# Order of the tail of the attention pass: context transpose moved ahead of the query transpose, and the gate projection split into a context part and a query part

A Trainium2 kernel in raw Bass, reviewed for correctness before it was run.

## The reference

~~~python
import numpy as np
import jax
import jax.numpy as jnp
def _softmax(x, axis=-1):
    return jax.nn.softmax(x, axis=axis)
def _gelu(x):
    return jax.nn.gelu(x, approximate=True)
def _silu(x):
    return jax.nn.silu(x)
def _sigmoid(x):
    return jax.nn.sigmoid(x)
def _layernorm(x, axis=-1, eps=1e-05):
    m = jnp.mean(x, axis=axis, keepdims=True)
    v = jnp.var(x, axis=axis, keepdims=True)
    return (x - m) / jnp.sqrt(v + eps)
def _scatter_add(tgt, idx, src, axis=0):
    return tgt.at[idx].add(src)
def _segment_sum(src, seg, n):
    return jax.ops.segment_sum(src, seg, n)
kernel_name = 'mk_decoder_preln_d1_seqx_r4_4d487b'
def setup_inputs(seed: int=0):
    np.random.seed(seed)
    _w = jnp.asarray
    def _rec_inputs():
        import jax
        import jax.numpy as jnp
        _rk = jax.random.key(seed)
        x = -0.0003929 + 0.9999 * jax.random.normal(jax.random.fold_in(_rk, 1), (8, 256, 256), jnp.float32)
        _lenS = 256 - jax.random.randint(jax.random.fold_in(_rk, 7), (8,), 0, max(1, 256 // 4) + 1, jnp.int32)
        _lenS2 = 256 - jax.random.randint(jax.random.fold_in(_rk, 8), (8,), 0, max(1, 256 // 4) + 1, jnp.int32)
        _ctx_1024P = jax.random.normal(jax.random.fold_in(_rk, 11), (8, 16, 256), jnp.float32)
        _ctx_1024c = jax.random.dirichlet(jax.random.fold_in(_rk, 511), 0.3 * jnp.ones((16,), jnp.float32), (8, 256))
        _ctx_1024t = jnp.einsum('bsk,bkd->bsd', _ctx_1024c, _ctx_1024P)
        _ctx_1024t = _ctx_1024t * jax.lax.rsqrt(jnp.mean(jnp.square(_ctx_1024t)) + 1e-12) * 0.953939
        ctx_1024 = 2.81802e-05 + 1.00001 * (_ctx_1024t + 0.3 * jax.random.normal(jax.random.fold_in(_rk, 611), (8, 256, 256), jnp.float32))
        itok_SxS2_0_2016 = jax.random.randint(jax.random.fold_in(_rk, 12), (256, 256), 0, 2017, jnp.int32)
        return (x, ctx_1024, itok_SxS2_0_2016)
    x, ctx_1024, itok_SxS2_0_2016 = _rec_inputs()
    def _L0_attn_setup():
        import jax, jax.numpy as jnp
        import numpy as np
        H = 16
        key = jax.random.key(seed)
        ks = jax.random.split(key, 7)
        B, L, D, d = (1, 256, 256, 256 // H)
        s = 0.02
        return {'x': jax.random.normal(ks[0], (B, L, D), jnp.float32), 'Wq': jax.random.normal(ks[1], (D, D), jnp.float32) * s, 'Wk': jax.random.normal(ks[2], (D, D), jnp.float32) * s, 'Wv': jax.random.normal(ks[3], (D, D), jnp.float32) * s, 'Wo': jax.random.normal(ks[4], (D, D), jnp.float32) * s, 'gw': jax.random.normal(ks[5], (1, d), jnp.float32) * s, 'sw': jax.random.normal(ks[6], (1, d), jnp.float32) * s}
    _L0_attn_all = _L0_attn_setup()
    _L0_attn_in = {k: v for k, v in _L0_attn_all.items() if k in ('Wq', 'Wk', 'Wv', 'Wo', 'gw', 'sw')}
    del _L0_attn_all
    def _L0_xattn_setup():
        import jax, jax.numpy as jnp
        import numpy as np
        B, S, DIM, NH = (64, 64, 256, 8)
        DH = DIM // NH
        EPS = 1e-06
        LN_EPS = 1e-05
        def _make_hops(n):
            hops = np.zeros((n, n), dtype=np.int64)
            cur = 1
            for i in range(n):
                for j in range(i + 1, n):
                    hops[i, j] = cur
                    hops[j, i] = cur
                    cur += 1
            return (hops, cur)
        def _mlstm_forward(q, k, v, igate_w, igate_b, fgate_w, fgate_b, rpe, ln_w, ln_b, hops):
            Bq, Sq, _ = q.shape
            pos_emb = rpe[hops]
            gate_in = jnp.concatenate([q, k, v], axis=-1)
            ig = gate_in @ igate_w.T + igate_b
            fg = gate_in @ fgate_w.T + fgate_b
            ig = jnp.transpose(ig, (0, 2, 1))
            fg = jnp.transpose(fg, (0, 2, 1))
            qh = q.reshape(Bq, Sq, NH, DH).transpose(0, 2, 1, 3)
            kh = k.reshape(Bq, Sq, NH, DH).transpose(0, 2, 1, 3)
            vh = v.reshape(Bq, Sq, NH, DH).transpose(0, 2, 1, 3)
            log_f = jax.nn.log_sigmoid(fg)
            csum = jnp.cumsum(log_f, axis=-1)
            csum = jnp.concatenate([jnp.zeros((Bq, NH, 1), csum.dtype), csum], axis=-1)
            lfm = csum[:, :, :, None] - csum[:, :, None, :]
            ltr = jnp.tril(jnp.ones((Sq, Sq), dtype=bool))
            log_fg_matrix = jnp.where(ltr, lfm[:, :, 1:, 1:], -jnp.inf)
            log_D = log_fg_matrix + ig[:, :, None, :]
            max_log_D = jnp.max(log_D, axis=-1, keepdims=True)
            D = jnp.exp(log_D - max_log_D)
            k_scaled = kh / np.sqrt(DH).astype(np.float32)
            pe = pos_emb.reshape(Sq, Sq, NH, DH)
            k_hop = jnp.einsum('bhvc,vmhc->bhvm', qh, pe)
            qk = jnp.einsum('bhsd,bhtd->bhst', qh, k_scaled)
            C = (qk + k_hop) * D
            normalizer = jnp.maximum(jnp.abs(jnp.sum(C, axis=-1, keepdims=True)), jnp.exp(-max_log_D))
            Cn = C / (normalizer + EPS)
            h = Cn @ vh
            mu = jnp.mean(h, axis=-1, keepdims=True)
            var = jnp.mean(jnp.square(h - mu), axis=-1, keepdims=True)
            hn = (h - mu) / jnp.sqrt(var + LN_EPS)
            w = (1.0 + ln_w).reshape(NH, DH)
            b = ln_b.reshape(NH, DH)
            hn = hn * w[None, :, None, :] + b[None, :, None, :]
            return hn.transpose(0, 2, 1, 3).reshape(Bq, Sq, DIM)
        key = jax.random.key(seed)
        ks = jax.random.split(key, 8)
        hops_np, curnum = _make_hops(S)
        return {'q': jax.random.normal(ks[0], (B, S, DIM), dtype=jnp.float32), 'k': jax.random.normal(ks[1], (B, S, DIM), dtype=jnp.float32), 'v': jax.random.normal(ks[2], (B, S, DIM), dtype=jnp.float32), 'igate_w': jax.random.normal(ks[3], (NH, 3 * DIM), dtype=jnp.float32) * 0.02, 'igate_b': jax.random.normal(ks[4], (NH,), dtype=jnp.float32) * 0.1, 'fgate_w': jax.random.normal(ks[5], (NH, 3 * DIM), dtype=jnp.float32) * 0.02, 'fgate_b': jnp.linspace(3.0, 6.0, NH, dtype=jnp.float32), 'rpe': jax.random.normal(ks[6], (curnum, DIM), dtype=jnp.float32) * 0.02, 'ln_w': jax.random.normal(ks[7], (DIM,), dtype=jnp.float32) * 0.1, 'ln_b': jnp.zeros((DIM,), dtype=jnp.float32), 'hops': jnp.asarray(hops_np)}
    _L0_xattn_all = _L0_xattn_setup()
    _L0_xattn_in = {k: v for k, v in _L0_xattn_all.items() if k in ('igate_w', 'igate_b', 'fgate_w', 'fgate_b', 'rpe', 'ln_w', 'ln_b')}
    del _L0_xattn_all
    def _L0_ffn_setup():
        import jax, jax.numpy as jnp
        import numpy as np
        B, L, D, I, E, K = (2, 512, 256, 1024, 8, 2)
        LN_EPS = 1e-05
        def _layernorm(x, g, b):
            m = jnp.mean(x, axis=-1, keepdims=True)
            v = jnp.mean(jnp.square(x - m), axis=-1, keepdims=True)
            return (x - m) * jax.lax.rsqrt(v + LN_EPS) * g + b
        key = jax.random.key(seed)
        ks = jax.random.split(key, 4)
        return {'hidden_states': jax.random.normal(ks[0], (B, L, D), dtype=jnp.float32), 'rn_g': jnp.ones((D,), jnp.float32), 'rn_b': jnp.zeros((D,), jnp.float32), 'router_w': jax.random.normal(ks[1], (E, D), jnp.float32) * 0.02, 'router_b': jnp.zeros((E,), jnp.float32), 'ln_g': jnp.ones((E, D), jnp.float32), 'ln_b': jnp.zeros((E, D), jnp.float32), 'w1': jax.random.normal(ks[2], (E, D, I), jnp.float32) * 0.02, 'b1': jnp.zeros((E, I), jnp.float32), 'w2': jax.random.normal(ks[3], (E, I, D), jnp.float32) * 0.02, 'b2': jnp.zeros((E, D), jnp.float32)}
    _L0_ffn_all = _L0_ffn_setup()
    _L0_ffn_in = {k: v for k, v in _L0_ffn_all.items() if k in ('rn_g', 'rn_b', 'router_w', 'router_b', 'ln_g', 'ln_b', 'w1', 'b1', 'w2', 'b2')}
    del _L0_ffn_all
    return {'x': x, 'ctx_1024': ctx_1024, 'itok_SxS2_0_2016': itok_SxS2_0_2016, 'L0_attn_Wq': _L0_attn_in['Wq'], 'L0_attn_Wk': _L0_attn_in['Wk'], 'L0_attn_Wv': _L0_attn_in['Wv'], 'L0_attn_Wo': _L0_attn_in['Wo'], 'L0_attn_gw': _L0_attn_in['gw'], 'L0_attn_sw': _L0_attn_in['sw'], 'L0_xattn_igate_w': _L0_xattn_in['igate_w'], 'L0_xattn_igate_b': _L0_xattn_in['igate_b'], 'L0_xattn_fgate_w': _L0_xattn_in['fgate_w'], 'L0_xattn_fgate_b': _L0_xattn_in['fgate_b'], 'L0_xattn_rpe': _L0_xattn_in['rpe'], 'L0_xattn_ln_w': _L0_xattn_in['ln_w'], 'L0_xattn_ln_b': _L0_xattn_in['ln_b'], 'L0_ffn_rn_g': _L0_ffn_in['rn_g'], 'L0_ffn_rn_b': _L0_ffn_in['rn_b'], 'L0_ffn_router_w': _L0_ffn_in['router_w'], 'L0_ffn_router_b': _L0_ffn_in['router_b'], 'L0_ffn_ln_g': _L0_ffn_in['ln_g'], 'L0_ffn_ln_b': _L0_ffn_in['ln_b'], 'L0_ffn_w1': _L0_ffn_in['w1'], 'L0_ffn_b1': _L0_ffn_in['b1'], 'L0_ffn_w2': _L0_ffn_in['w2'], 'L0_ffn_b2': _L0_ffn_in['b2']}
def reference(x, ctx_1024, itok_SxS2_0_2016, L0_attn_Wq, L0_attn_Wk, L0_attn_Wv, L0_attn_Wo, L0_attn_gw, L0_attn_sw, L0_xattn_igate_w, L0_xattn_igate_b, L0_xattn_fgate_w, L0_xattn_fgate_b, L0_xattn_rpe, L0_xattn_ln_w, L0_xattn_ln_b, L0_ffn_rn_g, L0_ffn_rn_b, L0_ffn_router_w, L0_ffn_router_b, L0_ffn_ln_g, L0_ffn_ln_b, L0_ffn_w1, L0_ffn_b1, L0_ffn_w2, L0_ffn_b2):
    import jax
    import jax.numpy as jnp
    def _L0_attn_ref(x, Wq, Wk, Wv, Wo, gw, sw):
        import jax, jax.numpy as jnp
        import numpy as np
        H = 16
        B, L, D = x.shape
        d = D // H
        Q = (x @ Wq.T).reshape(B, L, H, d)
        K = (x @ Wk.T).reshape(B, L, H, d)
        V = (x @ Wv.T).reshape(B, L, H, d)
        KV = jnp.einsum('blhd,blhe->blhde', K, V)
        g = jax.nn.sigmoid(x.reshape(B, L, H, d) @ gw.T)
        g = jnp.clip(g, 1e-06, None)
        log_c = jnp.clip(jnp.cumsum(jnp.log(g), axis=1), -30.0, 30.0)
        Gc = (jnp.exp(log_c) + 1e-06)[..., None]
        R = jax.nn.silu(K @ sw.T)[..., None]
        S = jnp.cumsum(KV * R / Gc, axis=1) * Gc
        out = jnp.einsum('blhd,blhde->blhe', Q, S).reshape(B, L, D)
        return out @ Wo.T
    def _L0_xattn_ref(q, k, v, igate_w, igate_b, fgate_w, fgate_b, rpe, ln_w, ln_b, hops):
        import jax, jax.numpy as jnp
        import numpy as np
        B, S, DIM, NH = (64, 64, 256, 8)
        DH = DIM // NH
        EPS = 1e-06
        LN_EPS = 1e-05
        def _make_hops(n):
            hops = np.zeros((n, n), dtype=np.int64)
            cur = 1
            for i in range(n):
                for j in range(i + 1, n):
                    hops[i, j] = cur
                    hops[j, i] = cur
                    cur += 1
            return (hops, cur)
        def _mlstm_forward(q, k, v, igate_w, igate_b, fgate_w, fgate_b, rpe, ln_w, ln_b, hops):
            Bq, Sq, _ = q.shape
            pos_emb = rpe[hops]
            gate_in = jnp.concatenate([q, k, v], axis=-1)
            ig = gate_in @ igate_w.T + igate_b
            fg = gate_in @ fgate_w.T + fgate_b
            ig = jnp.transpose(ig, (0, 2, 1))
            fg = jnp.transpose(fg, (0, 2, 1))
            qh = q.reshape(Bq, Sq, NH, DH).transpose(0, 2, 1, 3)
            kh = k.reshape(Bq, Sq, NH, DH).transpose(0, 2, 1, 3)
            vh = v.reshape(Bq, Sq, NH, DH).transpose(0, 2, 1, 3)
            log_f = jax.nn.log_sigmoid(fg)
            csum = jnp.cumsum(log_f, axis=-1)
            csum = jnp.concatenate([jnp.zeros((Bq, NH, 1), csum.dtype), csum], axis=-1)
            lfm = csum[:, :, :, None] - csum[:, :, None, :]
            ltr = jnp.tril(jnp.ones((Sq, Sq), dtype=bool))
            log_fg_matrix = jnp.where(ltr, lfm[:, :, 1:, 1:], -jnp.inf)
            log_D = log_fg_matrix + ig[:, :, None, :]
            max_log_D = jnp.max(log_D, axis=-1, keepdims=True)
            D = jnp.exp(log_D - max_log_D)
            k_scaled = kh / np.sqrt(DH).astype(np.float32)
            pe = pos_emb.reshape(Sq, Sq, NH, DH)
            k_hop = jnp.einsum('bhvc,vmhc->bhvm', qh, pe)
            qk = jnp.einsum('bhsd,bhtd->bhst', qh, k_scaled)
            C = (qk + k_hop) * D
            normalizer = jnp.maximum(jnp.abs(jnp.sum(C, axis=-1, keepdims=True)), jnp.exp(-max_log_D))
            Cn = C / (normalizer + EPS)
            h = Cn @ vh
            mu = jnp.mean(h, axis=-1, keepdims=True)
            var = jnp.mean(jnp.square(h - mu), axis=-1, keepdims=True)
            hn = (h - mu) / jnp.sqrt(var + LN_EPS)
            w = (1.0 + ln_w).reshape(NH, DH)
            b = ln_b.reshape(NH, DH)
            hn = hn * w[None, :, None, :] + b[None, :, None, :]
            return hn.transpose(0, 2, 1, 3).reshape(Bq, Sq, DIM)
        return _mlstm_forward(q, k, v, igate_w, igate_b, fgate_w, fgate_b, rpe, ln_w, ln_b, hops)
    def _L0_ffn_ref(hidden_states, rn_g, rn_b, router_w, router_b, ln_g, ln_b, w1, b1, w2, b2):
        import jax, jax.numpy as jnp
        import numpy as np
        B, L, D, I, E, K = (2, 512, 256, 1024, 8, 2)
        LN_EPS = 1e-05
        def _layernorm(x, g, b):
            m = jnp.mean(x, axis=-1, keepdims=True)
            v = jnp.mean(jnp.square(x - m), axis=-1, keepdims=True)
            return (x - m) * jax.lax.rsqrt(v + LN_EPS) * g + b
        normed = _layernorm(hidden_states, rn_g, rn_b)
        logits = (jnp.einsum('bld,ed->ble', normed, router_w) + router_b).astype(jnp.float32)
        top_w, top_idx = jax.lax.top_k(logits, K)
        top_w = jax.nn.softmax(top_w, axis=-1).astype(hidden_states.dtype)
        onehot = jax.nn.one_hot(top_idx, E, dtype=top_w.dtype)
        combine = jnp.einsum('blke,blk->ble', onehot, top_w)
        out = jnp.zeros_like(hidden_states)
        for e in range(E):
            h = _layernorm(hidden_states, ln_g[e], ln_b[e])
            h = jax.nn.gelu(jnp.einsum('bld,di->bli', h, w1[e]) + b1[e], approximate=False)
            h = jnp.einsum('bli,id->bld', h, w2[e]) + b2[e]
            out = out + combine[..., e:e + 1] * h
        return out
    x = x + _L0_attn_ref(_layernorm(x, axis=-1), L0_attn_Wq, L0_attn_Wk, L0_attn_Wv, L0_attn_Wo, L0_attn_gw, L0_attn_sw)
    x = x + _L0_xattn_ref(_layernorm(x, axis=-1), ctx_1024, ctx_1024, L0_xattn_igate_w, L0_xattn_igate_b, L0_xattn_fgate_w, L0_xattn_fgate_b, L0_xattn_rpe, L0_xattn_ln_w, L0_xattn_ln_b, itok_SxS2_0_2016)
    x = x + _L0_ffn_ref(_layernorm(x, axis=-1), L0_ffn_rn_g, L0_ffn_rn_b, L0_ffn_router_w, L0_ffn_router_b, L0_ffn_ln_g, L0_ffn_ln_b, L0_ffn_w1, L0_ffn_b1, L0_ffn_w2, L0_ffn_b2)
    return x
_drawn_inputs = setup_inputs
def setup_inputs(seed=0):
    import zlib
    import numpy as np
    out = dict(_drawn_inputs(seed))
    spreads = {'L0_xattn_ln_b': (0.0, 0.1),
     'L0_ffn_rn_g': (1.0, 0.2),
     'L0_ffn_rn_b': (0.0, 0.1),
     'L0_ffn_router_b': (0.0, 0.1),
     'L0_ffn_ln_g': (1.0, 0.2),
     'L0_ffn_ln_b': (0.0, 0.1),
     'L0_ffn_b1': (0.0, 0.1),
     'L0_ffn_b2': (0.0, 0.1)}
    factors = {}
    for name, (base, spread) in spreads.items():
        noise = np.random.default_rng([zlib.crc32(name.encode()), seed]).standard_normal(out[name].shape)
        drawn = base * np.exp(spread * noise) if base else spread * noise
        out[name] = jnp.asarray(drawn.astype(out[name].dtype))
    for name, factor in factors.items():
        out[name] = (out[name] * factor).astype(out[name].dtype)
    return out
~~~

## The kernel before

This version passed the check below.

Parts that the change does not touch are left out, as marked.

~~~python
from contextlib import ExitStack
import numpy as np
import concourse.bass as bass
from concourse import mybir
from concourse.bass import ds
F32 = mybir.dt.float32
I32 = mybir.dt.int32
ALU = mybir.AluOpType
ACT = mybir.ActivationFunctionType
AX = mybir.AxisListType.X
P = 128
B, S, D = 8, 256, 256
T = B * S // P
HA, DA = 16, 16
HX, DX = 8, 32
E, I = 8, 1024
KC = D // P
HC = HA // KC
XC = HX // KC
LN_EPS = 1e-5
MLSTM_EPS = 1e-6
C_ID, C_TRI, C_TRIREV, C_ONE, C_BLK = 0, 128, 256, 384, 512
C_HM16, C_HM32, C_IOTA = 640, 648, 652
C_TOK, C_CNT, C_TILE, C_RESET, C_PAD, C_W = 660, 676, 692, 732, 860, 869
NT = 2 * B * S // P + E * (P - 1) // P
ROW = D + 1 + E
NBLK = 257
GRP = 8
NPRE = 64
NRING = 24
NFIRST = 6
NMIX = P // GRP
U_W = 17400
NGS = (NPRE + NRING) // GRP
# ... lines 35 to 68 left out
def build(nc, x_d, ctx_d, ctxr_d, idx_d, cst_d, wqT_d, wkT_d, wvT_d, woT_d, wk_d, gw_d, sw_d, wg_d, gb_d,
          rpe_d, lnw_d, lnb_d, rng_d, rnb_d, rw_d, rb_d, lg_d, lb_d, w1_d, b1_d, w2_d, b2_d, out_d):
    ctx = ExitStack()
    with ctx:
        phase = ExitStack()
        held = []
        def sem(name):
            h = phase.enter_context(nc.semaphore(name))
# ... lines 77 to 92 left out
        def sb(name, shape, dt=F32):
            return ctx.enter_context(nc.sbuf_tensor(name, shape, dt))
# ... lines 95 to 102 left out
        X = sb("X", [P, T, D])
        QT = sb("QT", [P, KC, B, S])
        KH = sb("KH", [P, (NBLK + 1) * HX * B])
        RING = sb("RING", [P, NRING * D])
        U = sb("U", [P, U_W])
        eps_ap = sb("eps", [P, 2])
        pad_v = sb("pad_v", [P, 8])
        PET = sb("PET", [P, 3, 512])
        GT = sb("GT", [P, 2, 2, HX, B])
        hopi = sb("hopi", [P, NBLK], I32)
        EX = sb("EX", [P, 2, HX * B])
        AT = sb("AT", [P, 2, HX * B])
        psum = [ctx.enter_context(nc.psum_tensor(f"ps{k}", [P, 512], F32)) for k in range(8)]
        slots = sb("slots", [P, 2 * T], I32)
        tile_e = sb("tile_e", [P, NT], I32)
        m_dram = nc.dram_tensor("run_max", [HX * B, S], F32).ap()
        rows_dram = nc.dram_tensor("slot_rows", [NT * P, ROW], F32).ap()
# ... lines 120 to 139 left out
        def passes(eng, step):
            with eng.Fori(0, B // 2 - 1) as i:
                step(i, False)
            step(B // 2 - 1, True)
        cu = Carve(U, U_W)
        ce = Carve(PET[:, :, :].rearrange("p a b -> p (a b)"), 3 * 512)
        wqT, wkT, woT = cu(KC, D), cu(KC, D), cu(KC, D)
        wvx = cu(KC, D + 2 * HA)
        wg6 = cu(6, 2 * HX)
        gbias = cu(2 * HX)
        gwc, swc, swb = cu(1), cu(1), cu(HC)
        xna = [ce(2, D) for _ in range(2)]
        xn = [cu(2, D) for _ in range(2)]
        xnT = [cu(KC, S) for _ in range(2)]
        qT = [cu(KC, S) for _ in range(2)]
        kT = [cu(KC, S) for _ in range(2)]
        ktok = [xn[u][:, 0, :] for u in range(2)]
        v2 = [[cu(HA, 2 * DA), cu(HA, 2 * DA)], [cu(HA, 2 * DA), ce(HA, 2 * DA)]]
        vx = [cu(2, D + 2 * HA) for _ in range(2)]
        am = [cu(2, 4, P) for _ in range(2)]
        sm = [cu(KC, P) for _ in range(2)]
        qblk = [cu(2, HC, P) for _ in range(2)]
        gcT = [qblk[u][:, 0, 0:4, :].rearrange("p a b -> p (a b)").rearrange("p (k s) -> p k s", k=KC)
               for u in range(2)]
        lgx = [qblk[u][:, 0, 4:8, :].rearrange("p a b -> p (a b)").rearrange("p (c h e) -> p c h e", c=2, e=DA)
               for u in range(2)]
        cx = [cu(2, D) for _ in range(2)]
        st = [cu(2, 6) for _ in range(2)]
        mv = [cu(2, 2) for _ in range(2)]
        rstd = [cu(2) for _ in range(2)]
        eg = [cu(2, 2 * HA) for _ in range(2)]
        lgg = [cu(2, HA) for _ in range(2)]
        gc = [cu(2, HA) for _ in range(2)]
        coef = [cu(2, HA) for _ in range(2)]
        wkN = qblk[0][:, 0, 0:4, :].rearrange("p a (b c) -> p (a b c)", b=1).rearrange("p (k n) -> p k n", k=KC)
        sp_on = ctx.enter_context(nc.semaphore("sp_on"))
        gat = [ctx.enter_context(nc.semaphore(f"gathered{k}")) for k in range(NGS)]
        ld_idx, ld_cst, ld_x, ld_w = sem("ld_idx"), sem("ld_cst"), sem("ld_x"), sem("ld_w")
        w_ready, w_full = sem("w_ready"), sem("w_full")
        ch_v, ch_a = sem("ch_v"), sem("ch_a")
        mv_r, rstd_r, xn_r = sems("mv_r"), sems("rstd_r"), sems("xn_r")
        mv2_r, rstd2_r, q_r = sems("mv2_r"), sems("rstd2_r"), sems("q_r")
        eg_r, g_r, lg_r, gc_r, vp_r = sems("eg_r"), sems("g_r"), sems("lg_r"), sems("gc_r"), sems("vp_r")
        qb_r, av_d, att_r, cx_r, gct_r, lgx_r = sems("qb_r"), sems("av_d"), sems("att_r"), sems("cx_r"), sems("gct_r"), sems("lgx_r")
        T_full, T_cp, P_full, P_cp = sems("T_full"), sems("T_cp"), sems("P_full"), sems("P_cp")
        S_full, S_cp = sems("S_full"), sems("S_cp")
        TU, PU, SU = 3, 10, 8
        T_XN, T_Q, T_CX = range(TU)
        P_QT, P_KT, P_V0, P_V1, P_KTOK, P_CUM, P_STATE, P_GCT, P_OUT, P_GATE = range(PU)
        def rows_of(n):
            if n < NFIRST or NFIRST + NRING <= n < NPRE + NRING:
                k = n if n < NFIRST else n - NRING
                return KH[:, k * D:(k + 1) * D]
            k = (n - NFIRST if n < NPRE else n - NPRE - NRING) % NRING
            return RING[:, k * D:(k + 1) * D]
        def packed(v):
            return v.rearrange("p (a s) e -> p a (s e)", s=2).rearrange("p a (s e) -> p a s e", e=DA)[:, :, 0:4:3, :]
        def gather(pool, n):
            dst = rows_of(n)
            pool.indirect_dma_start(out=dst, out_offset=None, in_=rpe_d,
                                    in_offset=bass.IndirectOffsetOnAxis(ap=hopi[:, n:n + 1], axis=0)) \
                .then_inc(gat[n // GRP % NGS], 16)
        with nc.Block() as block:
            @block.sync
            def _(sp):
                sp.dma_start(hopi[:, :], idx_d).then_inc(ld_idx, 16)
                prime(sp, T_cp, P_cp, S_cp, att_r)
                sp.dma_start(X[:, 0:4], x_d[0:2].rearrange("b (c p) d -> p (b c) d", p=P)).then_inc(ld_x, 16)
                sp.dma_start(cst[:, :], cst_d).then_inc(ld_cst, 16)
                for dst, src in ((wqT, wqT_d), (wkT, wkT_d), (wvx[:, :, 0:D], wvT_d), (woT, woT_d), (wkN, wk_d)):
                    sp.dma_start(dst, src.rearrange("(k p) n -> p k n", p=P)).then_inc(ld_w, 16)
                sp.dma_start(wg6, wg_d.rearrange("(k p) n -> p k n", p=P)).then_inc(ld_w, 16)
                sp.dma_start(gbias, gb_d.partition_broadcast(P)).then_inc(ld_w, 16)
                sp.dma_start(gwc, gw_d).then_inc(ld_w, 16)
                sp.dma_start(swc, sw_d).then_inc(ld_w, 16)
                sp.dma_start(X[:, 4:T], x_d[2:B].rearrange("b (c p) d -> p (b c) d", p=P)).then_inc(ld_x, 16)
                with sp.Fori(0, B // 2) as i:
                    for u in range(2):
                        sp.wait_ge(T_cp[u], TU * i + 1)
                        sp.sem_inc(sp_on, 1)
                        sp.dma_start(cx[u], ctx_d[ds(2 * i + u, 1)].rearrange("o (c p) d -> p (o c) d", p=P)) \
                            .then_inc(cx_r[u], 16)
            @block.gpsimd
            def _(pool):
# ... lines 224 to 227 left out
            def _(pe):
# ... lines 229 to 231 left out
                for k in range(KC):
                    for o in range(KC):
                        mm = pe.matmul(bank(0, 512)[:, k * HA + o * HC:k * HA + (o + 1) * HC],
                                       wkN[:, o, k * P:(k + 1) * P], swb, start=True, stop=True)
                mm.then_inc(w_full, 1)
                pe.wait_ge(w_ready, 2)
                def turn(dst, src, last_sem):
                    for k in range(KC):
                        for c in range(2):
                            mm = pe.transpose(dst[:, k, c * P:(c + 1) * P], src[:, c, k * P:(k + 1) * P], ident)
                    mm.then_inc(last_sem, 1)
                with pe.Fori(0, B // 2) as i:
                    def t_xn(u):
                        pe.wait_ge(xn_r[u], i + 1)
                        pe.wait_ge(T_cp[u], TU * i + T_XN + 1)
                        turn(bank(4 * u, KC, S), xna[u], T_full[u])
                    def p_feat(u, w, use):
                        pe.wait_ge(T_cp[u], TU * i + T_XN + 1 + 1)
                        pe.wait_ge(P_cp[u], PU * i + use + 1)
                        o = bank(4 * u + 1, KC, S)
                        for j in range(KC):
                            for k in range(KC):
                                mm = pe.matmul(o[:, j, :], w[:, k, j * P:(j + 1) * P], xnT[u][:, k, :],
                                               start=(k == 0), stop=(k == KC - 1))
                        mm.then_inc(P_full[u], 1)
                    def p_tok(u, w, n, c, use):
                        pe.wait_ge(P_cp[u], PU * i + use + 1)
                        for k in range(KC):
                            mm = pe.matmul(bank(4 * u + 1, n), xnT[u][:, k, c * P:(c + 1) * P], w[:, k, 0:n],
                                           start=(k == 0), stop=(k == KC - 1))
                        mm.then_inc(P_full[u], 1)
                    def cum(u):
                        pe.wait_ge(lg_r[u], i + 1)
                        pe.wait_ge(P_cp[u], PU * i + P_CUM + 1)
                        o = bank(4 * u + 1, 2, HA)
                        pe.matmul(o[:, 0, :], tri, lgg[u][:, 0, :], start=True, stop=True)
                        pe.matmul(o[:, 1, :], ones, lgg[u][:, 0, :], start=True, stop=False)
                        pe.matmul(o[:, 1, :], tri, lgg[u][:, 1, :], start=False, stop=True).then_inc(P_full[u], 1)
                    def state(u):
                        pe.wait_ge(vp_r[u], i + 1)
                        pe.wait_ge(P_cp[u], PU * i + P_STATE + 1)
                        o = bank(4 * u + 1, KC, P)
                        for j in range(KC):
                            mm = pe.matmul(o[:, j, :], ktok[u][:, j * P:(j + 1) * P],
                                           packed(v2[u][0])[:, j * XC:(j + 1) * XC],
                                           start=True, stop=True)
                        mm.then_inc(P_full[u], 1)
                    def score(u, n):
                        c, j, half = n // 4, n // 2 % 2, n % 2
                        pe.wait_ge(qb_r[u], 4 * i + n // 2 + 1)
                        if n == 0:
                            pe.wait_ge(P_cp[u], PU * i + P_KT + 1 + 1)
                        pe.wait_ge(S_cp[u], SU * i + n + 1)
                        pe.matmul(bank(4 * u + 2, 512), kT[u][:, j, c * P:(c + 1) * P],
                                  qblk[u][:, n // 2 % 2, half:HC:2, :],
                                  start=True, stop=True).then_inc(S_full[u], 1)
                    def values(u, n):
                        c, j, half = n // 4, n // 2 % 2, n % 2
                        if n == 0:
                            pe.wait_ge(att_r[u], i + 1)
                        o = bank(4 * u + 3, KC, S)[:, j, c * P:(c + 1) * P]
                        if c == 1 and half == 0:
                            if j == 0:
                                pe.wait_ge(P_cp[u], PU * i + P_STATE + 1 + 1)
                            pe.matmul(o, sm[u][:, j, :], qT[u][:, j, P:S], start=True, stop=False, skip_group_check=True)
                        pe.wait_ge(S_cp[u], SU * i + n + 1 + 1)
                        for hh in range(4):
                            mm = pe.matmul(o[32 * hh:32 * hh + 32], v2[u][c][:, j * HC + 2 * hh + half, :],
                                           am[u][:, n % 2, hh, :], start=(c == 0 and half == 0), stop=(half == 1),
                                           skip_group_check=True)
                        mm.then_inc(av_d[u], 1)
                    def gates_feat(u):
                        pe.wait_ge(P_cp[u], PU * i + P_GCT + 1)
                        pe.wait_ge(lgx_r[u], i + 1)
                        o = bank(4 * u + 1, KC, S)
                        for j in range(KC):
                            lx = [lgx[u][:, c, j * HC:(j + 1) * HC].rearrange("p h e -> p (h e)") for c in range(2)]
                            pe.matmul(o[:, j, 0:P], lx[0], tri, start=True, stop=True)
                            pe.matmul(o[:, j, P:S], lx[0], ones, start=True, stop=False)
                            mm = pe.matmul(o[:, j, P:S], lx[1], tri, start=False, stop=True)
                        mm.then_inc(P_full[u], 1)
                    def p_out(u):
                        pe.wait_ge(att_r[u], i + 1 + 1)
                        pe.wait_ge(P_cp[u], PU * i + P_OUT + 1)
                        for c in range(2):
                            for k in range(KC):
                                mm = pe.matmul(bank(4 * u + 1, 2, D)[:, c, :], xnT[u][:, k, c * P:(c + 1) * P],
                                               woT[:, k, :], start=(k == 0), stop=(k == KC - 1))
                        mm.then_inc(P_full[u], 1)
                    def t_q(u):
                        pe.wait_ge(q_r[u], i + 1)
                        pe.wait_ge(T_cp[u], TU * i + T_Q + 1)
                        turn(bank(4 * u, KC, S), xn[u], T_full[u])
                    def t_cx(u):
                        pe.wait_ge(cx_r[u], 16 * i + 16)
                        pe.wait_ge(T_cp[u], TU * i + T_CX + 1)
                        turn(bank(4 * u, KC, S), cx[u], T_full[u])
                    def gates(u):
                        pe.wait_ge(T_cp[u], TU * i + T_CX + 1 + 1)
                        pe.wait_ge(P_cp[u], PU * i + P_GATE + 1)
                        o = bank(4 * u + 1, 2, 2 * HX)
                        for c in range(2):
                            for k in range(4):
                                src = qT[u] if k < 2 else kT[u]
                                mm = pe.matmul(o[:, c, :], src[:, k % 2, c * P:(c + 1) * P], wg6[:, k, :],
                                               start=(k == 0), stop=(k == 3))
                        mm.then_inc(P_full[u], 1)
                    def both(f, *a):
                        for u in range(2):
                            f(u, *a)
                    both(t_xn)
                    both(p_feat, wqT, P_QT)
                    both(p_feat, wkT, P_KT)
                    both(p_tok, wvx, D + 2 * HA, 0, P_V0)
                    both(p_tok, wvx, D + 2 * HA, 1, P_V1)
                    both(p_tok, wkT, D, 0, P_KTOK)
                    both(score, 0)
                    both(cum)
                    both(state)
                    for n in range(1, SU):
                        both(score, n)
                        both(values, n - 1)
                    both(gates_feat)
                    both(values, SU - 1)
                    both(p_out)
                    both(t_q)
                    both(t_cx)
                    both(gates)
            @block.scalar
            def _(act):
                act.preload_act_table_set("natural_log_exp_and_others")
                def rs(i, u, ready, done, link):
                    act.wait_ge(ready[u], i + 1)
                    link(nc.scalar.activation(rstd[u], mv[u][:, :, 1], ACT.Ln, bias=eps_ap[:, 0:1]))
                    nc.scalar.activation(rstd[u], rstd[u], ACT.Exp, scale=-0.5).then_inc(done[u], 1)
                HEAD, CHAIN = 2, 4
                link = Chain(act, ch_a)
                for u in range(2):
                    rs(0, u, mv_r, rstd_r, link)
                def step(i, last):
                    link = Chain(act, ch_a, HEAD + i * CHAIN)
                    def t_copy(u, dsts, use):
                        act.wait_ge(T_full[u], TU * i + use + 1)
                        for dst in dsts:
                            ins = nc.scalar.activation(dst, bank(4 * u, KC, S), ACT.Copy)
                        ins.then_inc(T_cp[u], 1)
                    def p_copy(u, dst, shape, use):
                        act.wait_ge(P_full[u], PU * i + use + 1)
                        nc.scalar.activation(dst, bank(4 * u + 1, *shape), ACT.Copy).then_inc(P_cp[u], 1)
                    for u in range(2):
                        t_copy(u, [xnT[u]], T_XN)
                    for u in range(2):
                        p_copy(u, qT[u], (KC, S), P_QT)
                    for u in range(2):
                        p_copy(u, kT[u], (KC, S), P_KT)
                    for c in range(2):
                        for u in range(2):
                            p_copy(u, vx[u][:, c, :], (D + 2 * HA,), P_V0 + c)
                    for u in range(2):
                        act.wait_ge(P_cp[u], PU * i + P_V1 + 1 + 1)
                        nc.scalar.activation(eg[u], vx[u][:, :, D:D + 2 * HA], ACT.Exp, scale=-1.0).then_inc(eg_r[u], 1)
                    for u in range(2):
                        p_copy(u, ktok[u], (D,), P_KTOK)
                    for u in range(2):
                        act.wait_ge(g_r[u], i + 1)
                        nc.scalar.activation(lgg[u], coef[u], ACT.Ln).then_inc(lg_r[u], 1)
                    for u in range(2):
                        act.wait_ge(P_cp[u], PU * i + P_CUM + 1 + 1)
                        nc.scalar.activation(gc[u], gc[u], ACT.Exp).then_inc(gc_r[u], 1)
                    if not last:
                        for u in range(2):
                            rs(i + 1, u, mv_r, rstd_r, link)
                    for u in range(2):
                        act.wait_ge(S_full[u], SU * i + 6)
                        nc.scalar.activation(lgx[u], lgg[u].unsqueeze(3).to_broadcast([P, 2, HA, DA]), ACT.Copy)                             .then_inc(lgx_r[u], 1)
                    for u in range(2):
                        act.wait_ge(P_cp[u], PU * i + P_GCT + 1 + 1)
                        nc.scalar.activation(gcT[u], gcT[u], ACT.Exp).then_inc(gct_r[u], 1)
                    for u in range(2):
                        rs(i, u, mv2_r, rstd2_r, link)
                    for u in range(2):
                        t_copy(u, [QT[:, :, ds(2 * i + u, 1), :].squeeze(2) if not last else QT[:, :, 2 * i + u, :], qT[u]], T_Q)
                    for u in range(2):
                        t_copy(u, [kT[u]], T_CX)
                    assert last or link.n == CHAIN
                passes(act, step)
            @block.vector
            def _(dve):
                dve.wait_ge(ld_cst, 16)
                dve.wait_ge(ld_w, 16 * 9)
                nc.vector.memset(eps_ap[:, 0:1], LN_EPS)
                nc.vector.memset(eps_ap[:, 1:2], LN_EPS ** 2)
                nc.vector.memset(wvx[:, :, D:D + 2 * HA], 0.0).then_inc(ch_v, 1)
                nc.vector.tensor_scalar(swb, hm16, swc, None, ALU.mult).then_inc(w_ready, 1)
                nc.vector.tensor_tensor(wg6[:, 2:4, :], wg6[:, 2:4, :], wg6[:, 4:6, :], ALU.add)
                dve.wait_ge(ch_v, 1)
                for k in range(KC):
                    nc.vector.tensor_scalar(wvx[:, k, D + k * HC:D + (k + 1) * HC], hm16, gwc, None, ALU.mult)
                dve.wait_ge(w_full, 1)
                nc.vector.tensor_copy(wvx[:, :, D + HA:D + 2 * HA], bank(0, KC, HA)).then_inc(w_ready, 1)
                def spacer():
                    nc.vector.memset(pad_v[:, pads[0] % 8:pads[0] % 8 + 1], 0.0)
                    pads[0] += 1
                pads = [0]
                for u in range(2):
                    for c in range(2):
                        ins = nc.vector.memset(v2[u][c], 0.0)
                def stats(i, u, done, link):
                    t0 = 4 * i + 2 * u
                    spacer()
                    for c in range(2):
                        ins = nc.vector.bn_stats(st[u][:, c, :], X[:, ds(t0 + c, 1)].rearrange("p o d -> p (o d)"))
                    link(ins)
                    spacer()
                    for c in range(2):
                        ins = nc.vector.bn_aggr(mv[u][:, c, :], st[u][:, c, :])
                    ins.then_inc(done[u], 1)
                def norm(i, u, dst, ready, done):
                    dve.wait_ge(ready[u], i + 1)
                    t0 = 4 * i + 2 * u
# ... lines 452 to 462 left out
                HEAD, CHAIN = 3, 16
                def step(i, last):
                    link = Chain(dve, ch_v, HEAD + i * CHAIN)
                    def blocks(u, m):
                        c, j = m // 2, m % 2
                        if m == 0:
                            dve.wait_ge(P_cp[u], PU * i + P_QT + 1 + 1)
                        if m >= 2:
                            dve.wait_ge(S_full[u], SU * i + 2 * (m - 2) + 2)
                        q = qT[u][:, j, c * P:(c + 1) * P].unsqueeze(1).to_broadcast([P, HC, P])
                        nc.vector.tensor_tensor(qblk[u][:, m % 2], q, hm16.unsqueeze(2).to_broadcast([P, HC, P]),
                                                ALU.mult).then_inc(qb_r[u], 1)
# ... lines 475 to 491 left out
                    for u in range(2):
                        dve.wait_ge(P_full[u], PU * i + P_CUM + 1)
                        ins = nc.vector.tensor_scalar(gc[u], bank(4 * u + 1, 2, HA), -30.0, 30.0, ALU.max, ALU.min)
                        ins.then_inc(P_cp[u], 1)
                        dve.wait_ge(lg_r[u], i + 1)
                        link(nc.vector.tensor_tensor(coef[u], vx[u][:, :, D + HA:D + 2 * HA], eg[u][:, :, HA:2 * HA],
# ... lines 498 to 509 left out
                    for n in range(1, SU):
# ... lines 511 to 513 left out
                        for u in range(2):
                            masked(u, n)
                        if n == 3 and not last:
                            for u in range(2):
                                stats(i + 1, u, mv_r, link)
                        if n == 5 and not last:
                            for u in range(2):
                                norm(i + 1, u, xna, rstd_r, xn_r)
                        if n == 1:
                            for u in range(2):
                                dve.wait_ge(P_full[u], PU * i + P_STATE + 1)
                                ins = nc.vector.tensor_tensor(sm[u], bank(4 * u + 1, KC, P),
                                                              blkm.unsqueeze(1).to_broadcast([P, KC, P]), ALU.mult)
                                ins.then_inc(P_cp[u], 1)
                    for u in range(2):
                        dve.wait_ge(P_full[u], PU * i + P_GCT + 1)
                        nc.vector.tensor_scalar(gcT[u], bank(4 * u + 1, KC, S), -30.0, 30.0, ALU.max, ALU.min) \
                            .then_inc(P_cp[u], 1)
                    for u in range(2):
                        dve.wait_ge(gct_r[u], i + 1)
# ... lines 534 to 536 left out
                    for u in range(2):
                        dve.wait_ge(P_full[u], PU * i + P_OUT + 1)
                        xt = X[:, ds(4 * i + 2 * u, 2), :]
                        nc.vector.tensor_tensor(xt, bank(4 * u + 1, 2, D), xt, ALU.add).then_inc(P_cp[u], 1)
                        dve.wait_ge(P_cp[u], PU * i + P_OUT + 1 + 1)
                    for u in range(2):
                        stats(i, u, mv2_r, link)
                    for u in range(2):
                        norm(i, u, xn, rstd2_r, q_r)
                    for u in range(2):
                        dve.wait_ge(P_full[u], PU * i + P_GATE + 1)
                        for c in range(2):
                            o = GT[:, c, :, :, ds(2 * i + u, 1)].rearrange("p g h o -> p (g h) o")
                            ins = nc.vector.tensor_tensor(o, bank(4 * u + 1, 2, 2 * HX)[:, c, :].unsqueeze(2),
                                                          gbias.unsqueeze(2), ALU.add)
                        ins.then_inc(P_cp[u], 1)
                    assert last or link.n == CHAIN, link.n
                passes(dve, step)
        next_phase()
        QBLK = U[:, 0:KC * XC * B * S].rearrange("p (j h b s) -> p j h b s", j=KC, h=XC, b=B)
# ... lines 557 to 560 left out
        NPAIR = (NBLK + 1) // 2
        NGRP = (NBLK + GRP - 1) // GRP
# ... lines 563 to 594 left out
        def copies(copy, wait, e):
            for q in range(NPAIR + 4):
                if q < NPAIR and q % 2 == e:
                    turn_copy(copy, wait, q)
                g = (q - 6) // 4
                if q >= 6 and q % 4 == 2 and g < NGRP - 1 and (1 if g < NMIX else g % 2) == e:
                    group_copy(copy, wait, g)
            if (NGRP - 1) % 2 == e:
                group_copy(copy, wait, NGRP - 1)
        with nc.Block() as block:
# ... lines 605 to 610 left out
            def _(pool):
                for n in range(NPRE + NRING, NBLK):
                    last = n - NRING if n >= NPRE + 2 * NRING else n - NPRE - NRING + NFIRST
                    pool.wait_ge(turned, last // 2 + 1)
                    gather(pool, n)
            @block.tensor
            def _(pe):
                def turn(q):
# ... lines 619 to 624 left out
                    for n in tiles(q):
                        src = rows_of(n)
                        for j in range(KC):
                            mm = pe.transpose(o[:, n % 2, j, :], src[:, j * P:(j + 1) * P], ident)
                    mm.then_inc(turned, 1)
                def products(q):
                    pe.wait_ge(pet_r[q % 2], q // 2 + 1)
                    g = 2 * q // GRP
                    if 2 * q % GRP == 0 and g >= 2:
                        pe.wait_ge(kh_cp[g % 2], g // 2)
                    pet = PET[:, q % 3, :].rearrange("p (n j m) -> p n j m", n=2, j=KC)
                    for n in tiles(q):
                        for j in range(KC):
                            if g < NMIX:
                                o = mixed(g)[n % GRP // 4].rearrange("p n (j h b) s -> p n j h b s", j=KC, h=XC)[:, n % 4, j]
                                if n == 0:
                                    rhs = QBLK[:, j, :, :, S - 1:S].to_broadcast([P, XC, B, 2])
                                else:
                                    rhs = QBLK[:, j, :, :, n - 1:S - n + 1:S - 2 * n]
                            else:
                                o = bank(4 + 2 * (g % 2), GRP, KC, XC, B)[:, n % GRP, j]
                                rhs = QBLK[:, j, :, :, n - 1]
                            mm = pe.matmul(o, pet[:, n % 2, j, :], rhs, start=True, stop=True, skip_group_check=True)
                    mm.then_inc(prod, 1)
                for q in range(NPAIR + 2):
# ... lines 650 to 669 left out
        R = HX * B
# ... lines 671 to 720 left out
        NVX = DX + 1
# ... lines 722 to 739 left out
        AU, BU = 4, 3
        with nc.Block() as block:
# ... lines 742 to 803 left out
            def _(pe):
# ... lines 805 to 812 left out
                def score(i, u, m):
                    j, q, b = m // 3, m % 3, ds(2 * i + u, 1)
                    if m % 2 == 0:
                        pe.wait_ge(A_cp[u], AU * i + m // 2 + 1 + 1)
                    else:
                        pe.wait_ge(A_cp[u], AU * i + 1 + 1)
                        pe.wait_ge(B_cp[u], BU * i + m // 2 + 1)
                    o = bank(4 * u + m % 2, 512)
                    if q < 2:
                        rhs = QBLK[:, j, 2 * q:2 * q + 2, b, :].rearrange("p h o s -> p h (o s)")
                        lhs = mk[u][:, j, 0:P]
                    else:
                        rhs = QBLK[:, j, :, b, P:S].rearrange("p h o s -> p h (o s)")
                        lhs = mk[u][:, j, P:S]
                    pe.matmul(o, lhs, rhs, start=True, stop=True).then_inc((B_full if m % 2 else A_full)[u], 1)
                def values(i, u, j):
                    pe.wait_ge(c_r[j], 3 * (2 * i + u) + 3)
# ... lines 830 to 832 left out
                    for hh in range(XC):
                        h = j * XC + hh
                        for c in range(2):
                            o = bank(4 * u + 2 + c, HX, NVX)[:, h, :]
                            mm = pe.matmul(o, Dm[j][:, hh, c * P:(c + 1) * P], v1[u][:, 0, h, :],
                                           start=True, stop=(c == 0), skip_group_check=True)
                        mm = pe.matmul(o, Dm[j][:, hh, S:S + P], v1[u][:, 1, h, :],
                                       start=False, stop=True, skip_group_check=True)
                    mm.then_inc(pv_r[j], 1)
                keys(0, 0)
# ... lines 843 to 866 left out
            def _(act):
# ... lines 868 to 894 left out
                HEAD, STEP = link.n, 6
# ... lines 896 to 911 left out
            def _(dve):
                def weights(i, u, m):
                    j, q = m // 3, m % 3
                    b = ds(2 * i + u, 1)
                    cpd = (B_cp if m % 2 else A_cp)[u]
                    dve.wait_ge((B_full if m % 2 else A_full)[u], (BU if m % 2 else AU) * i + m // 2 + 3 - 2 * (m % 2))
                    if q < 2:
                        kh = KHv[:, 1:S + 1, j * XC + 2 * q:j * XC + 2 * q + 2, b].rearrange("p s h o -> p h (s o)")
                        n, w, d = 2, S, Dm[j][:, 2 * q:2 * q + 2, 0:S]
                    else:
                        kh = KHv[:, 0:P, j * XC:(j + 1) * XC, b].rearrange("p s h o -> p h (s o)")
                        n, w, d = XC, P, Dm[j][:, :, S:S + P]
# ... lines 924 to 927 left out
                    if q == 2:
                        nc.vector.tensor_tensor(tt[:, :, ::-1], sc[:, :, ::-1], kh, ALU.add).then_inc(cpd, 1)
                    else:
                        nc.vector.tensor_tensor(tt, sc, kh, ALU.add).then_inc(cpd, 1)
                    dve.wait_ge(cpd, (BU if m % 2 else AU) * i + m // 2 + 3 - m % 2)
                    if q == 0:
                        dve.wait_ge(dec_r[j], 2 * i + u + 1)
# ... lines 935 to 969 left out
                STEP = 18
# ... lines 971 to 989 left out
        ZR = RING[:, 0:T * ROW].rearrange("p (t w) -> p t w", w=ROW)
        combT = QT[:, 0, :, :].rearrange("p b s -> p (b s)")
        FS = 4
# ... lines 993 to 1001 left out
        OH = [cl(T, E) for _ in range(2)]
# ... lines 1003 to 1013 left out
        with nc.Block() as block:
# ... lines 1015 to 1040 left out
            def _(pe):
# ... lines 1042 to 1061 left out
                pe.wait_ge(f_pk, 1)
                pe.matmul(bank(0, T * E), tri, picked.rearrange("p t e -> p (t e)"), start=True, stop=True)
                pe.matmul(bank(1, T * E), ones, picked.rearrange("p t e -> p (t e)"), start=True, stop=True).then_inc(f_ps, 1)
                pe.wait_ge(f_cb, 1)
                pe.wait_ge(f_ld, 16)
# ... lines 1067 to 1071 left out
                for t in range(T):
                    mm = pe.matmul(bank(t // 2, 2, D)[:, t % 2], combT[0:E, t * P:(t + 1) * P], b2s[0:E],
                                   start=True, stop=True)
                mm.then_inc(f_bb, 1)
            @block.scalar
# ... lines 1077 to 1094 left out
            def _(dve):
# ... lines 1096 to 1106 left out
                FCHAIN = FS
# ... lines 1108 to 1136 left out
                def wide(a):
                    return a.unsqueeze(2).to_broadcast([P, T, E])
                src = LG
                for k, m in enumerate((M1, M2)):
                    link(nc.vector.tensor_reduce(out=m, in_=src, op=ALU.max, axis=AX))
                    link(nc.vector.tensor_tensor(EQ, src, wide(m), ALU.is_ge))
                    link(nc.vector.tensor_tensor(EQ, EQ, iota, ALU.mult))
                    link(nc.vector.tensor_reduce(out=IX, in_=EQ, op=ALU.min, axis=AX))
                    link(nc.vector.tensor_tensor(OH[k], iota, wide(IX), ALU.is_equal))
                    if k == 0:
                        link(nc.vector.tensor_scalar(LG2, OH[0], -3.0e38, None, ALU.mult))
                        link(nc.vector.tensor_tensor(LG2, LG2, LG, ALU.add))
                        src = LG2
                nc.vector.tensor_tensor(picked, OH[0], OH[1], ALU.add).then_inc(f_pk, 1)
                nc.vector.tensor_tensor(M2, M2, M1, ALU.subtract).then_inc(f_df, 1)
# ... lines 1152 to 1185 left out
        NI = I // P
# ... lines 1187 to 1335 left out
def kernel(**inputs):
# ... lines 1337 to 1340 left out
    arrays = {
# ... lines 1342 to 1344 left out
        "wk": v["L0_attn_Wk"], "gw": np.tile(v["L0_attn_gw"].reshape(DA, 1), (HC, 1)),
        "sw": np.tile(v["L0_attn_sw"].reshape(DA, 1), (HC, 1)), "wg": wg,
# ... lines 1347 to 1357 left out
    args = [nc.dram_tensor(k, a.shape, mybir.dt.from_np(a.dtype), kind="ExternalInput").ap() for k, a in arrays.items()]
    out = nc.dram_tensor("out", (B * S + P, D), F32, kind="ExternalOutput").ap()
# ... lines 1360 to 1362 left out
~~~

## The change

At the end of each trip the tensor engine would otherwise wait for the second layer norm before it can transpose the new queries. The context transpose and the half of the gate projection that needs only the context do not depend on that norm, so they now run first and fill the wait. The gate matmuls are split into `gates(u, 0)` over `kT` and `gates(u, 1)` over `qT`, which accumulate into one PSUM tile and signal `P_full` once. The scalar engine evacuates `T_CX` before `T_Q` to match, and the use numbers are swapped.

~~~diff
--- before.py
+++ after.py
@@ -183,9 +183,9 @@
         qb_r, av_d, att_r, cx_r, gct_r, lgx_r = sems("qb_r"), sems("av_d"), sems("att_r"), sems("cx_r"), sems("gct_r"), sems("lgx_r")
         T_full, T_cp, P_full, P_cp = sems("T_full"), sems("T_cp"), sems("P_full"), sems("P_cp")
         S_full, S_cp = sems("S_full"), sems("S_cp")
         TU, PU, SU = 3, 10, 8
-        T_XN, T_Q, T_CX = range(TU)
+        T_XN, T_CX, T_Q = range(TU)
         P_QT, P_KT, P_V0, P_V1, P_KTOK, P_CUM, P_STATE, P_GCT, P_OUT, P_GATE = range(PU)
         def rows_of(n):
             if n < NFIRST or NFIRST + NRING <= n < NPRE + NRING:
                 k = n if n < NFIRST else n - NRING
@@ -325,18 +325,23 @@
                     def t_cx(u):
                         pe.wait_ge(cx_r[u], 16 * i + 16)
                         pe.wait_ge(T_cp[u], TU * i + T_CX + 1)
                         turn(bank(4 * u, KC, S), cx[u], T_full[u])
-                    def gates(u):
-                        pe.wait_ge(T_cp[u], TU * i + T_CX + 1 + 1)
-                        pe.wait_ge(P_cp[u], PU * i + P_GATE + 1)
+                    def gates(u, part):
+                        src = (kT, qT)[part][u]
+                        if part == 0:
+                            pe.wait_ge(T_cp[u], TU * i + T_CX + 1 + 1)
+                            pe.wait_ge(P_cp[u], PU * i + P_GATE + 1)
+                        else:
+                            pe.wait_ge(T_cp[u], TU * i + T_Q + 1 + 1)
                         o = bank(4 * u + 1, 2, 2 * HX)
                         for c in range(2):
-                            for k in range(4):
-                                src = qT[u] if k < 2 else kT[u]
-                                mm = pe.matmul(o[:, c, :], src[:, k % 2, c * P:(c + 1) * P], wg6[:, k, :],
-                                               start=(k == 0), stop=(k == 3))
-                        mm.then_inc(P_full[u], 1)
+                            for k in range(KC):
+                                mm = pe.matmul(o[:, c, :], src[:, k, c * P:(c + 1) * P], wg6[:, 2 * (1 - part) + k, :],
+                                               start=(part == 0 and k == 0), stop=(part == 1 and k == KC - 1),
+                                               skip_group_check=True)
+                        if part == 1:
+                            mm.then_inc(P_full[u], 1)
                     def both(f, *a):
                         for u in range(2):
                             f(u, *a)
                     both(t_xn)
@@ -353,11 +358,12 @@
                         both(values, n - 1)
                     both(gates_feat)
                     both(values, SU - 1)
                     both(p_out)
+                    both(t_cx)
+                    both(gates, 0)
                     both(t_q)
-                    both(t_cx)
-                    both(gates)
+                    both(gates, 1)
             @block.scalar
             def _(act):
                 act.preload_act_table_set("natural_log_exp_and_others")
                 def rs(i, u, ready, done, link):
@@ -407,13 +413,13 @@
                     for u in range(2):
                         act.wait_ge(P_cp[u], PU * i + P_GCT + 1 + 1)
                         nc.scalar.activation(gcT[u], gcT[u], ACT.Exp).then_inc(gct_r[u], 1)
                     for u in range(2):
+                        t_copy(u, [kT[u]], T_CX)
+                    for u in range(2):
                         rs(i, u, mv2_r, rstd2_r, link)
                     for u in range(2):
                         t_copy(u, [QT[:, :, ds(2 * i + u, 1), :].squeeze(2) if not last else QT[:, :, 2 * i + u, :], qT[u]], T_Q)
-                    for u in range(2):
-                        t_copy(u, [kT[u]], T_CX)
                     assert last or link.n == CHAIN
                 passes(act, step)
             @block.vector
             def _(dve):
~~~

## The check

The check is the build for the chip, then a run in the instruction-level simulator with its race detector on. The run must end, and the outputs must be finite and agree with the reference within bounds. The ways it can end:

A. it passes
B. a data race: two accesses to the same memory (SBUF, PSUM or DRAM) that nothing orders, a PSUM bank conflict among them
C. a semaphore race: a wait that different increments can meet, or an increment or clear that is not ordered with a wait and can change what the wait sees
D. deadlock or hang: instructions wait on each other for ever, whether the build finds the cycle, the simulator stops, or the run times out
E. NaN or inf turns up in an output or on the way
F. wrong values: finite, but they differ from the reference by more than the check allows
G. a read of memory that was never written or still holds another tile's data, or an access out of bounds
H. the build refuses the kernel: no space, an operand or instruction that the hardware rules do not allow, or a check of the builder such as low-precision accumulation
I. the chip stops the program with an error

## The review, before the run

**PSUM accumulation in `gates`: least trusted.** The tile is `o = bank(4 * u + 1, 2, 2 * HX)`. `o[:, 0, :]` is columns 0–15 and `o[:, 1, :]` is columns 16–31 of one 2 KiB bank, over the same 128 partitions. The old code ran all four `k` for c=0 before c=1 began, so only one group was open at a time. The new code leaves both open between the parts. The order for one `u` is:

1. Part 0, c=0, k=0: `start` is true. The bank's bits are cleared, columns 0–15 are written and their bits are set.
2. Part 0, c=0, k=1: adds. Columns 0–15 hold the whole context term.
3. Part 0, c=1, k=0: `start=(part == 0 and k == 0)` is true again. This clears the bits of the whole bank, columns 0–15 included, then sets 16–31. The data stays.
4. Part 0, c=1, k=1: adds into 16–31.
5. Part 1, c=0, k=0: `start` is false, but the bits of columns 0–15 are clear, so it overwrites. The context term is lost.
6. Part 1, c=0, k=1: adds the second query chunk.
7. Part 1, c=1: the bits are set, so both chunks add correctly.

The Trainium skill's page "PSUM — Partial Sum Buffer" states this rule: a starting matmul clears the bits of the entire bank on the quadrants it writes, and a later non-starting matmul of another open group then overwrites without an error. The simulator follows the written bits. `skip_group_check=True`, new on this call, silences the check that would object to two open groups. The other matmuls that pass this flag, such as `values`, finish each group before the next start in the same bank and quadrant.

**Size of the damage.** For every batch, tokens 0–127 get input and forget gates of q·W + bias only. The missing term is ctx·(Wk+Wv). With weights of 0.02, two summed, 256 features and ctx near unit scale, its spread is about 0.02·√2·16 ≈ 0.45. The query term's spread is about 0.32. The gates enter `exp`, so key weights shift by tens of percent, and the per-head norm keeps the result at order one. Expert choice can move too. Everything stays finite, but the error is far above rounding.

**T semaphores: safe.** With one priming increment and `TU = 3`, PE waits `T_cp` at 3i+1 (XN), 3i+2 (CX) and 3i+3 (Q). ACT waits `T_full` at 3i+1, 3i+2 and 3i+3 in the same order. The next trip's XN needs 3i+4, which is the Q copy.

**P semaphores: safe.** Only part 1 increments `P_full`, so there are still ten per trip. Part 0 waits `P_cp` ≥ 10i+10, which includes DVE's read of the `P_OUT` bank. Nothing else uses bank 4u+1 between the parts.

**Deadlock: none found.** PE runs p_out, t_cx, gates 0, t_q, gates 1. ACT runs the gcT Exp, the CX copy, `rs`, then the Q copy. The CX copy needs only `cx_r` and earlier work. `t_q` needs `q_r`, which needs `rstd2_r` after the CX copy. No edge points backwards.

**`kT` overwritten earlier: safe.** Its visible readers, the scores, precede `t_cx` on PE, and ACT waits on `t_cx`'s increment. Part 0 waits for 3i+3, after the CX copy.

**`qT`: safe.** The Q copy follows `t_q`, which follows the state matmul and, through `q_r`, DVE's block reads. Part 1 waits `T_cp` ≥ 3i+4.

**`cx` reload: safe.** SP waits `T_cp` ≥ 3i+1, now the last Q copy, which is later than the CX copy it needs.

**Weights: safe.** `2 * (1 - part) + k` gives rows 2, 3 for context (already Wk+Wv) and 0, 1 for queries.

**Chain counts: safe.** `rs` still links four times per step; `t_copy` does not link.

Chances: A 4%, B 2%, C 1%, D 2%, E 1%, F 87%, G 1%, H 2%, I 0%.

Forecast: F.

## The result

The version gave wrong values.

~~~text
output 0 (8, 256, 256): relative error 1.166e-01 (under 2e-2 is asked for); farthest at (3, 10, 52): -0.8306304812431335 for 1.7046771049499512
~~~

## The repair

A later version passed the same check. Against the failing version:

~~~diff
--- before.py
+++ after.py
@@ -331,19 +331,19 @@
                         if part == 0:
                             pe.wait_ge(T_cp[u], TU * i + T_CX + 1 + 1)
                             pe.wait_ge(P_cp[u], PU * i + P_GATE + 1)
                         else:
                             pe.wait_ge(T_cp[u], TU * i + T_Q + 1 + 1)
                         o = bank(4 * u + 1, 2, 2 * HX)
                         for c in range(2):
                             for k in range(KC):
                                 mm = pe.matmul(o[:, c, :], src[:, k, c * P:(c + 1) * P], wg6[:, 2 * (1 - part) + k, :],
-                                               start=(part == 0 and k == 0), stop=(part == 1 and k == KC - 1),
+                                               start=(part == 0 and c == 0 and k == 0), stop=(part == 1 and k == KC - 1),
                                                skip_group_check=True)
                         if part == 1:
                             mm.then_inc(P_full[u], 1)
                     def both(f, *a):
                         for u in range(2):
                             f(u, *a)
                     both(t_xn)
                     both(p_feat, wqT, P_QT)
                     both(p_feat, wkT, P_KT)
~~~

## Why

**The fault.** The cause is the start flag in `gates`: `start=(part == 0 and k == 0)`. It does not name `c`, so it is true twice in part 0, once for c=0 and once for c=1. Both outputs are slices of one tile, `o = bank(4 * u + 1, 2, 2 * HX)`. `o[:, 0, :]` is columns 0–15 and `o[:, 1, :]` is columns 16–31 of the same bank, over the same 128 partitions.

By the Trainium skill's page "PSUM — Partial Sum Buffer", a starting matmul clears the written-bits of the whole bank on the quadrants it touches and leaves the data. A matmul without start adds where the bit is set and overwrites where it is clear. For one `u` the order is:

1. Part 0, c=0, k=0 starts: the bits of the bank are cleared, and columns 0–15 are written and marked.
2. Part 0, c=0, k=1 adds. Columns 0–15 now hold the full context term.
3. Part 0, c=1, k=0 starts again: the marks of columns 0–15 go, their data stays, and columns 16–31 are marked.
4. Part 0, c=1, k=1 adds.
5. Part 1, c=0, k=0 has no start. Its columns are unmarked, so it overwrites and the context term is lost.
6. Part 1, c=0, k=1 adds. Part 1, c=1 finds its marks set and adds correctly.

The earlier version ran all four `k` of c=0 before c=1 started, so the second start cleared the marks of a group already complete, which harmed nothing. Splitting the sum into two parts left the c=0 group open across the c=1 start.

**To the message.** In every batch the gates of tokens 0–127 lack ctx·(Wk+Wv), with a spread of about 0.02·√2·16 ≈ 0.45. The input gate enters `exp`, so key weights are wrong. Later tokens are hit too, since they read those keys and the running sum of forget gates. The result is finite and wrong: a relative error of 1.166e-01 where under 2e-2 is asked. The farthest element is at token 10 of batch 3, inside the first half.

**The repair.** One line changes, to `start=(part == 0 and c == 0 and k == 0)`. The single start still clears the whole bank. The first c=1 matmul then finds its columns unmarked and overwrites whatever was there, which is what a start would have done. Nothing clears the marks of columns 0–15 before part 1, so both halves accumulate. This cures the arithmetic and silences nothing. `skip_group_check=True` stands in the failing version and in the passing one, so it is not what separates them. The new use numbers, the reordered calls and the moved `t_copy` are also unchanged in the version that passed.

**Not settled.** No gate values are printed, so the missing term is derived from the code rather than read out. How far the error at (3, 10, 52) comes from attention itself, and how far from a changed expert choice, is not shown. No tool message shows what the build would say without `skip_group_check=True`.

## On a chip

Yes, it would do harm on a trn2 chip. The Trainium skill's PSUM page reports, from measurement, that a second start in the same bank and quadrant makes the first group's next matmul overwrite its partial sum, and that no error is raised. This kernel was not shown running on a chip.

## The review in hindsight

The review named the cause and the letter. The deciding step was to write out the matmuls of one `u` in issue order with the state of the bits, and to see at step 3 that `start=(part == 0 and k == 0)` "is true again" for c=1 while the c=0 sum still awaited part 1. Comparing with the old loop order explained why the same pair of starts had been harmless before.

Two points are thinner than they read. The damage paragraph gives the loss as one for the gates of tokens 0–127 and does not say that outputs of tokens 128–255 are affected as well, through the keys and the running sum. The sentence that `skip_group_check=True` "silences the check that would object" rests on the argument's name; no message printed here confirms it.

The semaphore, ordering and buffer counts it closed as safe agree with the outcome: the repair left all of them alone and passed.

## What to carry to other kernels

When a PSUM accumulation is split so that other work runs between its parts, list every start that falls in the same bank and quadrant while a sum is still open; one start clears the marks of the whole bank on the quadrants it writes, not only of its own columns. For several sums in disjoint columns of a bank that stay open together on trn2, check for each quadrant they write that start is set on the first matmul issued there and on no other, and that no other matmul marks their columns before their own first one; or else that the region was memset to zero first and start is set on no matmul there. Replay the flags in the new issue order, because a pattern that was right when groups ran one after another can fail once they overlap.
